# A change to a kernel

A Trainium2 kernel in raw Bass. Each change is traced through the code before it is run; then its result is given, and at the end why.

## The inputs

From the reference program:

~~~python
kernel_name = 'mk_gnn_preln_d4_gnn_r32_2ffb07'
~~~

The reference program's inputs, by name, type and shape:

~~~text
x: float32 [3125, 64]
src: int32 [103125]
dst: int32 [103125]
edge_type_16: int32 [103125]
edge_type_8: int32 [103125]
edge_weight1: float32 [103125, 1]
node_type_4: int32 [3125]
L0_gnn_weight: float32 [8, 64, 64]
L0_gnn_h_bias: float32 [64]
L0_gnn_loop_weight: float32 [64, 64]
L1_gnn_weight: float32 [16, 64, 64]
L2_gnn_weight1: float32 [64, 64]
L2_gnn_weight2: float32 [64, 64]
L3_gnn_Wk: float32 [4, 64, 64]
L3_gnn_Wq: float32 [4, 64, 64]
L3_gnn_Wv: float32 [4, 64, 64]
L3_gnn_Wa: float32 [4, 64, 64]
L3_gnn_rel_att: float32 [4, 8, 16, 16]
L3_gnn_rel_msg: float32 [4, 8, 16, 16]
L3_gnn_rel_pri: float32 [4, 8]
~~~

## The kernel

This version passes the check below. Parts that the changes do not touch are left out, as marked.

~~~python
from contextlib import ExitStack
import concourse.bass as bass
# ... lines 3 to 8 stand in the diff
ACT = mybir.ActivationFunctionType
AX_X = mybir.AxisListType.X
N = 3125
E = 103125
D = 64
NW = -(-N // P)
NP = NW * P
NB = NW + 1
EC = -(-E // P)
# ... lines 18 to 20 left out
T = 832
# ... lines 22 to 25 left out
G = 16
G3 = 8
AW = 68
WPB = 7
# ... lines 30 to 35 stand in the diff
EPS = 1e-5
FAR = 1.0e30
def acc_at(w):
    return (w // WPB) * BANK + (w % WPB) * AW
class Steps:
    def __init__(self, engine, sem):
        self.engine, self.sem, self.done, self.at, self.per = engine, sem, 0, None, 0
    def after(self, instruction):
        self.then(instruction)
        self.wait()
# ... lines 46 to 48 left out
    def wait(self, but=0):
        now = self.done - but if self.at is None else self.at * self.per + (self.done - but)
        self.engine.wait_ge(self.sem, now)
    def enter(self, index, per, first=0):
        self.at, self.per, self.entered = index, per, self.done
        self.done -= first * per
    def leave(self, turns, first=0):
        assert self.done + first * self.per - self.entered == self.per, (self.done, self.entered, self.per)
        self.at, self.done = None, self.entered + self.per * turns
class Group:
    def __init__(self, turn, half):
        self.turn, self.half, self.n = turn, half, turn * 2 + half
    def next(self):
        return Group(self.turn + self.half, 1 - self.half)
    def prev(self):
        return Group(self.turn - (1 - self.half), 1 - self.half)
    def second(self):
        return isinstance(self.n, int) and self.n == 1
def gnn_kernel(nc, x, src, dst, edge_type_16, edge_type_8, edge_weight1, node_type_4, w0, bias0,
# ... lines 68 to 74 stand in the diff
    with ExitStack() as ctx:
        def sb(name, shape, dt=F32):
            return ctx.enter_context(nc.sbuf_tensor(name, shape, dt))
        def sem(name):
            return ctx.enter_context(nc.semaphore(name))
        acc = ctx.enter_context(nc.psum_tensor("acc", [P, ACC_BANKS * BANK], F32))
        work = ctx.enter_context(nc.psum_tensor("work", [P, 4 * BANK], F32))
        def bank(i):
            return work[:, i * BANK:(i + 1) * BANK]
        ident = sb("ident", [P, P])
        identb = sb("identb", [P, P], BF16)
        before = sb("before", [P, P])
        ones = sb("ones", [P, P])
        iota = sb("iota", [P, T])
        iotab = sb("iotab", [P, P], BF16)
        part_i = sb("part_i", [P, 1], I32)
        part = sb("part", [P, 1])
        zeros = sb("zeros", [P, BANK], BF16)
        minus_far = sb("minus_far", [P, 1])
        half = sb("half", [P, 2])
        xs = sb("xs", [P, NW, D])
        hs = sb("hs", [P, NW, D])
# ... lines 97 to 102 stand in the diff
        local = sb("local", [P, T])
        weight = sb("weight", [P, T])
        winrow = sb("winrow", [P, T])
        acc_off = sb("acc_off", [P, T], I32)
        q_off = sb("q_off", [P, T], I32)
# ... lines 108 to 114 stand in the diff
        def cut(n, dt=F32):
            a = scratch[:, spos[0]:spos[0] + n]
            spos[0] += n
            assert spos[0] <= SCRATCH
            return a.bitcast(dt) if dt != F32 else a
        raw_src, raw_dst, raw_t16, raw_t8 = (cut(EC, I32) for _ in range(4))
# ... lines 121 to 123 left out
        win = cut(EC)
        isb = cut(EC)
# ... lines 126 to 128 left out
        pos_i = cut(EC, I32)
        recs_in = cut(EC * REC, I32).rearrange("p (c r) -> p c r", r=REC)
        far_edges = cut((T - EC) * REC, I32).rearrange("p (c r) -> p c r", r=REC)
        spos[0] = 0
        hT2 = cut(NP)
# ... lines 134 to 147 stand in the diff
        cur = sb("cur", [P, 2])
        small = sb("small", [P, 8])
        small_i = sb("small_i", [P, 2], I32)
# ... lines 151 to 157 stand in the diff
        wq_sb = sb("wq_sb", [P, 2, D])
# ... lines 159 to 161 left out
        pri = sb("pri", [D, R3])
# ... lines 163 to 174 stand in the diff
            return a.rearrange("p (g c) -> p g c", c=cols)
# ... lines 176 to 194 left out
        diff = [sb(f"diff{i}", [P, G3 * H]) for i in range(2)]
# ... lines 196 to 202 stand in the diff
        s_clear = sem("s_clear")
# ... lines 204 to 210 left out
        s_tiles = sem("s_tiles")
# ... lines 212 to 217 stand in the diff
        s_unpacked = sem("s_unpacked")
        s_sorted = sem("s_sorted")
        s_recs = [sem(f"s_recs{i}") for i in range(2)]
        s_clear3 = sem("s_clear3")
        s_weights3 = sem("s_weights3")
        s_types = sem("s_types")
        s_free3 = sem("s_free3")
# ... lines 225 to 230 left out
        class Layer:
            def __init__(self, n):
                self.norm = sem(f"l{n}_norm")
                if n != 2:
                    self.turned = sem(f"l{n}_turned")
# ... lines 236 to 248 stand in the diff
            def __init__(self, n):
                self.hots = sem(f"p{n}_hots")
# ... lines 251 to 254 left out
                self.scal = sem(f"p{n}_scal")
# ... lines 256 to 264 left out
        s_msg = sem("s_msg")
# ... lines 266 to 271 stand in the diff
        PAIRS = G3 // 2
        assert NG3 % 2 == 0
        TURNS = T // (2 * G)
# ... lines 275 to 280 stand in the diff
        s_comb, s_added = sem("s_comb"), sem("s_added")
        def store_table(sp, lay, table, width):
            rows = table.rearrange("(w p r) d -> w p (r d)", p=P, r=width // table.shape[1])
            for w in range(NW):
                sp.wait_ge(lay.taken[w % 2], w // 2 + 1)
                sp.dma_start(rows[w], piece(w, width)).then_inc(lay.stored[w % 4], 16)
# ... lines 287 to 290 left out
        def wait_stored(engine, lay):
            for i in range(4):
                engine.wait_ge(lay.stored[i], 16 * ((NW + 3 - i) // 4))
        def finish(sp):
            sp.wait_ge(s_final, 1)
            sp.dma_start(out[0:(NW - 1) * P, :].rearrange("(w p) d -> p w d", p=P), xs[:, 0:NW - 1, :]).then_inc(s_out, 16)
            sp.dma_start(out[(NW - 1) * P:N, :], xs[0:LASTN, NW - 1, :]).then_inc(s_out, 16)
            sp.wait_ge(s_out, 32)
        def load_group(sp, g):
            _, starts = nc.values_load_multi_w_load_instructions(
                start_i[0:1, bass.ds(g.n * G, G)], engines=[sp.engine], min_val=0, max_val=(T - 1) * P,
                skip_runtime_bounds_check_because="starts are sums of counts of edges")
# ... lines 303 to 308 stand in the diff
                for g in range(-(-NW // 4)):
                    n = min(4, NW - 4 * g) * P
                    act.wait_ge(L[0].turned, g + 1)
                    nc.scalar.activation(hT[0:D, g * 4 * P:g * 4 * P + n], bank(g % 2)[0:D, 0:n], ACT.Copy).then_inc(L[0].turned_sb, 1)
            if k == 3:
                for c in range(CHUNKS):
                    n = min(BANK, NP - c * BANK)
                    act.wait_ge(s_kvp, c + 1)
# ... lines 317 to 342 stand in the diff
                if w % 4 == 0 and w >= 8:
# ... lines 344 to 347 left out
        def node_pe(pe, k):
# ... lines 349 to 354 stand in the diff
                last = nc.tensor.matmul(acc[:, b * BANK:(b + 1) * BANK], identb[:, :], zeros[:, :], start=True, stop=False, skip_group_check=True)
            if k == 2:
                return
            pe.wait_ge(lay.norm, 1)
            turn_pe(pe, lay.turned, lay.turned_sb, D, lambda w: hs[:, w, :])
            wts = (w0_sb, w1_sb)[k]
            R = (R0, R1)[k]
            pe.wait_ge(s_weights, 16 * (5 + R0))
            for w in range(NW):
                pe.wait_ge(lay.turned_sb, w // 4 + 1)
                if w == 0:
# ... lines 366 to 403 stand in the diff
                if w % 4 == 0 and w >= 8:
# ... lines 405 to 418 left out
        def norm_dve(dve, steps, k):
            after = steps.after
            def wide(a):
# ... lines 422 to 448 left out
        def take_table(engine, lay, parity, width):
            for w in range(NW):
# ... lines 451 to 453 left out
                if w >= 4:
                    engine.wait_ge(lay.stored[w % 4], 16 * (w // 4))
                o = piece(w, width)
                i = work[:, w % 2 * 2 * BANK:w % 2 * 2 * BANK + width]
                if parity == 0:
                    nc.vector.tensor_copy(o, i).then_inc(lay.taken[0], 1)
                else:
# ... lines 461 to 518 stand in the diff
                a = acc[:, b * BANK:b * BANK + n * AW].rearrange("p (w c) -> p w c", c=AW)[:, :, 0:D]
                if k == 0:
                    ins = nc.vector.tensor_tensor(xs[:, ws, :], xs[:, ws, :], a, ALU.add)
                elif k == 1:
# ... lines 523 to 534 stand in the diff
                    nc.vector.tensor_copy(kvT[:, cols], bank(g % 2)[:, 0:cols.stop - cols.start]).then_inc(s_catT, 1)
                for g in range(-(-NW // 8)):
                    n = min(8, NW - 8 * g)
                    ws = slice(8 * g, 8 * g + n)
                    dve.wait_ge(s_comb, g + 1)
                    after(nc.vector.tensor_tensor(cs[:, ws, :], bank(2 + g % 2)[:, 0:n * D].rearrange("p (w d) -> p w d", d=D),
                                                  hist[:, 1, ws].unsqueeze(2).broadcast_to([P, n, D]), ALU.mult))
                    nc.vector.tensor_tensor(xs[:, ws, :], xs[:, ws, :], cs[:, ws, :], ALU.add).then_inc(s_added, 1)
# ... lines 543 to 549 stand in the diff
                falls_i[0:1, 0:1], engines=[engine.engine], min_val=0, max_val=EC * P,
                skip_runtime_bounds_check_because="it is a count of edges")
            return value
        def scatter_records(pool):
            with pool.Fori(0, EC // (2 * RB)) as it:
                for h in range(2):
                    pool.wait_ge(s_recst, it * 2 + (h + 1))
# ... lines 557 to 562 left out
        def rel3_pe(pe):
            pe.wait_ge(s_weights3, 16 * W3)
            pe.wait_ge(L[1].taken[1], NW // 2)
            for r in range(R3):
                last = nc.tensor.transpose(bank(2)[0:D, r * D:(r + 1) * D], att[:, r, :], ident[0:D, 0:D])
            last.then_inc(s_attp, 1)
            pe.wait_ge(s_attT, 1)
            for r in range(R3):
                last = nc.tensor.matmul(bank(3)[0:D, r * D:(r + 1) * D], attT[:, r, :], attT[:, r, :], start=True, stop=True)
            last.then_inc(s_relp, 1)
# ... lines 573 to 739 left out
            def step(g, first=False, left=2):
                if not first:
                    spread(g.prev(), range(1), g.second())
                if g.half == 0:
                    offsets[:] = load_offsets(pe, q_off, g.next(), (NW - 1) * D, min(left, 2))
                if left > 0:
                    pick(g.next(), offsets[g.half * G3:], first)
                if not first:
                    spread(g.prev(), range(1, 2), g.second())
                pe.wait_ge(s_parts, g.n + 1)
                if not first:
                    pe.wait_ge(s_partsT, g.n)
                nc.tensor.transpose(bank(3).bitcast(BF16)[0:3 * G3 * H, 0:P], a_parts[:, :, :].rearrange("p s c -> p (s c)"), identb[:, :]).then_inc(s_partsp, 1)
                if left > 1:
                    turn(g.next().next(), False)
                if not first:
                    spread(g.prev(), range(2, PAIRS), g.second())
# ... lines 757 to 770 left out
            def step(g, first=False, left=2):
                act.wait_ge(P1.hotT, g.n + 1)
                if not (first or g.second()):
                    act.wait_ge(s_mx, g.n * PAIRS - PAIRS)
                nc.scalar.activation(far[g.half].rearrange("p g e -> p (g e)"), hotT[g.half].rearrange("p g e -> p (g e)"), ACT.Identity,
                                     bias=minus_far[:, :], scale=FAR).then_inc(s_farm, 1)
                act.wait_ge(s_partsp, g.n + 1)
                nc.scalar.activation(partsT[g.half][:, :], bank(3).bitcast(BF16)[0:3 * G3 * H, 0:P], ACT.Copy).then_inc(s_partsT, 1)
                if left > 1:
                    turn(g.next().next(), False)
# ... lines 781 to 847 left out
            def step(g, first=False, left=2):
                if left > 1:
                    front(g.next().next(), False)
                if left > 0:
                    difference(g.next())
                    weigh(g.next())
# ... lines 854 to 880 left out
            def step(g, first=False, left=2):
                if left > 0:
                    pick(g.next(), first)
                if left > 1:
                    turn(g.next().next(), False)
                if g.half == 0:
                    offsets[:] = load_offsets(pe, acc_off, g, acc_at(NW - 1), 2)
                pe.wait_ge(s_hot3, g.n + 1)
                pe.wait_ge(s_msg, g.n + 1)
                pe.sem_inc(pe_held, 1)
                for j in range(G3):
                    last = nc.tensor.matmul(acc[:, bass.ds(offsets[g.half * G3 + j], AW)], hot3[g.half][:, j, :], msg[g.half][:, j, :], start=False, stop=False, skip_group_check=True)
                last.then_inc(s_sum, 1)
# ... lines 894 to 918 left out
            def step(g, first=False, left=2):
                if left > 0:
                    exponential(g.next(), first)
                    widen(g.next(), first)
                if left > 1:
                    turn(g.next().next(), False)
# ... lines 925 to 969 left out
                skip_runtime_bounds_check_because="tiles' windows are below NW")
            return offsets
        def pipeline(engine, step, steps=None, per=0):
# ... lines 973 to 985 left out
        def _(sp):
# ... lines 987 to 998 left out
            with sp.Fori(1, TURNS) as it:
                for h in range(2):
                    sp.wait_ge(s_recs[h], it * (16 * G))
# ... lines 1002 to 1018 stand in the diff
            act.wait_ge(s_clear, 2)
            act.dma_start(xs[:, 0:NW - 1, :], x[0:(NW - 1) * P, :].rearrange("(w p) d -> p w d", p=P)).then_inc(s_nodes, 16)
            act.dma_start(xs[0:LASTN, NW - 1, :], x[(NW - 1) * P:N, :]).then_inc(s_nodes, 16)
            act.dma_start(w0_sb[0:D, :, :], w0.rearrange("r i o -> i r o")).then_inc(s_weights, 16)
            act.dma_start(w1_sb[0:D, :, :], w1.rearrange("r i o -> i r o")).then_inc(s_weights, 16)
# ... lines 1024 to 1029 left out
            for i in range(2):
                rows = slice(i * D, (i + 1) * D)
                for weights, o, cols in ((wk, wkv_sb, slice(0, D)), (wv, wkv_sb, slice(D, P)), (wq, wq_sb, slice(0, D)), (wa, wa_sb, slice(0, D))):
                    act.dma_start(o[rows, :, cols], weights.rearrange("(j i) r c -> i r j c", i=2)[i]).then_inc(s_weights3, 16)
            for h in range(H):
                rows = slice(h * HS, (h + 1) * HS)
# ... lines 1036 to 1043 left out
        def _(pool):
# ... lines 1045 to 1068 left out
            with pool.Else():
                pool.dma_start(records[0:EC * P, :].rearrange("(p c) r -> p (c r)", p=P), recs_in[:, :, :].rearrange("p c r -> p (c r)")).then_inc(s_copied, 16)
# ... lines 1071 to 1077 stand in the diff
        def _(pe):
            pe.wait_ge(s_const, 1)
            node_pe(pe, 0)
            for i in range(2):
                pe.wait_ge(L[0].taken[i], (NW + 1 - i) // 2)
# ... lines 1083 to 1085 left out
            nc.tensor.matmul(work[0:NB, BANK:BANK + 1], totals[:, 0:NB], ones[:, 0:1], start=True, stop=True).then_inc(s_off, 1)
            pe.wait_ge(s_cnt, 1)
# ... lines 1088 to 1105 stand in the diff
            sums_pe(pe)
            output3_pe(pe)
        @block.vector
        def _(dve):
            steps = Steps(dve, s_dve)
            dve.memset(raw_dst[:, LASTP:EC], NW * P).then_inc(s_dve, 1)
            dve.memset(raw_next[:, LASTP - 1:EC], NW * P).then_inc(s_dve, 1)
            for a in (raw_src, raw_t8, raw_t16):
                dve.memset(a[:, LASTP:EC], 0).then_inc(s_dve, 1)
            dve.memset(raw_w[:, LASTP:EC], 0.0).then_inc(s_dve, 1)
            dve.wait_ge(s_dve, 6)
# ... lines 1117 to 1136 stand in the diff
            after(nc.vector.tensor_scalar(half[:, 1:2], half[:, 0:1], 2.0, None, ALU.add))
# ... lines 1138 to 1148 left out
            nc.vector.scalar_tensor_tensor(recs_in[:, :, 0], raw_src, float(R0), raw_t8, ALU.mult, ALU.add)
# ... lines 1150 to 1164 stand in the diff
                for j in range(7):
                    steps.wait(but=min(j, 3))
                    steps.then(nc.vector.tensor_scalar((isb, cum, picked, pos)[j % 4], win, buckets[:, j:j + 1], None, ALU.is_equal, ALU.add,
                                                       accum_out=totals[:, bass.ds(i * 7 + j, 1)]))
# ... lines 1169 to 1189 left out
            for c in range(2):
                cols = slice(c * HALF_T, (c + 1) * HALF_T)
                nc.vector.tensor_copy(winrow[:, cols], work[:, c * BANK:c * BANK + HALF_T])
# ... lines 1193 to 1198 stand in the diff
                after(nc.vector.tensor_tensor(geq[:, :], geq[:, :], local[:, :], ALU.add))
# ... lines 1200 to 1203 left out
            with dve.If(read_falls(dve) > 0):
# ... lines 1205 to 1220 left out
                with dve.Fori(1, EC // (2 * RB)) as it:
                    for h in range(2):
# ... lines 1223 to 1225 left out
                        nc.vector.tensor_copy(stage_rec[h][:, :, :], recs_in[:, bass.ds(it * (2 * RB) + h * RB, RB), :]).then_inc(s_recst, 1)
            for k in range(3):
                if k > 0:
                    norm_dve(dve, steps, k)
                if k < 2:
# ... lines 1231 to 1239 stand in the diff
            maxima_dve(dve, steps)
# ... lines 1241 to 1261 left out
~~~

## The check

Each version is built for the chip and then run in the instruction-level simulator with its race detector on. The run must end, and the outputs must be finite and agree with the reference within bounds. A version can fail by a data race, a semaphore race, a deadlock, NaN or inf, wrong values, a read of memory that it has not written, or a refusal by the build. The simulator fills memory that was never written with NaN and refuses most reads of bytes that still belong to an earlier tile. The race detector takes semaphore waits and drains, with what follows from them, as order. Queue order serves between TensorE's matmuls and transposes, except in the row-tile case below; on another engine it does not order a compute instruction's write after an earlier compute instruction's read, whatever the distance. It also counts as data races, when nothing orders them, two engines on one PSUM bank and 32-partition quadrant, reads included; two matmuls from different row tiles of one tiling mode into one bank and quadrant; and two Pool instructions in which different Q7 cores both read or both write the same 16 partitions, the cores being counted from each operand's start partition. A wait on an engine's compute instruction covers its earlier compute instructions. Most reads of SBUF or PSUM bytes last written under another tensor's name are refused, padding included.

## Change 1, to the kernel above

~~~diff
--- before.py
+++ after.py
@@ -3,6 +3,7 @@
 from concourse import mybir
 P = 128
 F32 = mybir.dt.float32
+F16 = mybir.dt.float16
 BF16 = mybir.dt.bfloat16
 I32 = mybir.dt.int32
 ALU = mybir.AluOpType
@@ -30,6 +31,11 @@
 BANK = 512
 SCRATCH = 17 * T
 ACC_BANKS = -(-NW // WPB)
+SW = -(-NW // 2)
+AC = SW * P
+DW = D + 1
+WIDE = 8
+WB = 4
 R0, R1, R3 = 8, 16, 8
 NT = 4
 H, HS = 4, 16
@@ -68,7 +74,7 @@
                loop0, w1, w2a, w2b, wk, wq, wv, wa, rel_att, rel_msg, rel_pri, out):
     table0 = nc.dram_tensor("table0", [NP * R0, D], F32, kind="Internal").ap()
     table1 = nc.dram_tensor("table1", [NP * R1, D], F32, kind="Internal").ap()
-    table2 = nc.dram_tensor("table2", [NP, D], F32, kind="Internal").ap()
+    counts = nc.dram_tensor("counts", [2 * NW, P, AC], F32, kind="Internal").ap()
     table3 = nc.dram_tensor("table3", [NP * R3, 2 * D], F32, kind="Internal").ap()
     records = nc.dram_tensor("records", [T * P, REC], I32, kind="Internal").ap()
     messages = nc.dram_tensor("messages", [T // G3, P, G3 * D], F32, kind="Internal").ap()
@@ -97,6 +103,11 @@
         cs = sb("cs", [P, NW, D])
         stat = sb("stat", [P, 4, NW])
         hist = sb("hist", [P, 2, NW])
+        need = sb("need", [P, T], I32)
+        ends = sb("ends", [1, NB], I32)
+        iotas = sb("iotas", [P, AC], F16)
+        degp = sb("degp", [P, 2 * SW, NW])
+        junk = sb("junk", [P, P], BF16)
         recs = sb("recs", [P, T, REC], I32)
         row8 = sb("row8", [P, T], I32)
         row16 = sb("row16", [P, T], I32)
@@ -108,7 +119,7 @@
         start_i = sb("start_i", [P, T], I32)
         iota_i = q_off
         digits = sb("digits", [P, 4 * T])
-        src_lo, src_hi, dst_lo, dst_hi = (digits[:, i * T:(i + 1) * T] for i in range(4))
+        keep = [digits[:, i * AC:(i + 1) * AC] for i in range(2)]
         tile_max = digits
         scratch = sb("scratch", [P, SCRATCH])
         spos = [0]
@@ -134,14 +145,14 @@
         typeT = cut(NP)
         hm = [cut(NP), cut(NP)]
         assert spos[0] <= SCRATCH
-        types_i = hm[1].bitcast(I32)
+        types_i = [recs[:, :, :].rearrange("p t r -> p (t r)")[:, 0:N], hm[1].bitcast(I32)[:, 0:N]]
         twice = hm[0].rearrange("p (w c) -> p w c", c=P)
         kvT = sb("kvT", [P, NP])
         q_parts = sb("q_parts", [P, 3, NW * D], BF16)
         hT = kvT
         totals = sb("totals", [P, CB])
         buckets = sb("buckets", [P, 7])
-        hcount = sb("hcount", [P, 2 * NW])
+        srci = sb("srci", [P, G], I32)
         falls = sb("falls", [P, 1])
         falls_i = sb("falls_i", [1, 1], I32)
         offs = sb("offs", [P, NB])
@@ -151,7 +162,7 @@
         geq = sb("geq", [P, T])
         deltab = sb("deltab", [P, P])
         w0_sb = sb("w0_sb", [D + 1, R0, D])
-        w1_sb = sb("w1_sb", [D + 1, R1, D])
+        w1_sb = sb("w1_sb", [D, R1, D])
         loop_sb = sb("loop_sb", [D + 1, D])
         w2_sb = sb("w2_sb", [P, D])
         wkv_sb = sb("wkv_sb", [P, 2, P])
@@ -163,12 +174,15 @@
         att = sb("att", [D, R3, D])
         stage_row = [sb(f"stage_row{i}", [P, RB], I32) for i in range(2)]
         stage_rec = [sb(f"stage_rec{i}", [P, RB, REC], I32) for i in range(2)]
-        stage_f = [sb(f"stage_f{i}", [P, 4, G]) for i in range(2)]
+        stage_f = [sb(f"stage_f{i}", [P, 2, G]) for i in range(2)]
         spos[0] = 0
         hot = [cut(G * P).rearrange("p (g d) -> p g d", d=P) for i in range(2)]
         hotb = [cut(G * P // 2, BF16).rearrange("p (g d) -> p g d", d=P) for i in range(2)]
-        hot_hi = [cut(G * NW // 2, BF16).rearrange("p (g d) -> p g d", d=NW) for i in range(2)]
-        ring = cut(2 * G * AW).rearrange("p (h g c) -> p h g c", h=2, c=AW)
+        wide = [cut(AC // 2, BF16) for i in range(WIDE)]
+        ring = kvT[:, 0:2 * G * D].rearrange("p (h g c) -> p h g c", h=2, c=D)
+        spos[0] = NW * P
+        hext = cut(NW * DW).rearrange("p (w c) -> p w c", c=DW)
+        block_in = [cut(AC) for i in range(5)] + [kvT[:, 0:AC]]
         spos[0] = 0
         def tiles3(cols, dt=F32):
             a = cut(G3 * cols // (2 if dt == BF16 else 1), dt)
@@ -196,7 +210,7 @@
         den = sb("den", [P, NW, H])
         evac = [sb(f"evac{i}", [P, 2 * BANK]) for i in range(2)]
         s_dve, s_pool = sem("s_dve"), sem("s_pool")
-        pool_held, pe_held, dve_held, sp_held = (sem(f"{e}_held") for e in ("pool", "pe", "dve", "sp"))
+        pool_held, pe_held, dve_held, sp_held, act_held = (sem(f"{e}_held") for e in ("pool", "pe", "dve", "sp", "act"))
         s_edges = sem("s_edges")
         s_nodes = sem("s_nodes")
         s_weights = sem("s_weights")
@@ -212,6 +226,7 @@
         s_geq = sem("s_geq")
         s_win = sem("s_win")
         s_starts = sem("s_starts")
+        s_ends = sem("s_ends")
         s_far = sem("s_far")
         s_recst = sem("s_recst")
         s_recout = [sem(f"s_recout{i}") for i in range(2)]
@@ -236,13 +251,13 @@
                     self.turned_sb = sem(f"l{n}_turned_sb")
                     self.made = sem(f"l{n}_made")
                     self.taken = [sem(f"l{n}_taken{i}") for i in range(2)]
-                self.stored = [sem(f"l{n}_stored{i}") for i in range(1 if n == 2 else 4)]
-                self.staged = sem(f"l{n}_staged")
-                self.gathered = [sem(f"l{n}_gathered{i}") for i in range(2)]
-                if n < 3:
-                    self.scal = sem(f"l{n}_scal")
-                    self.hots = sem(f"l{n}_hots")
+                    self.stored = [sem(f"l{n}_stored{i}") for i in range(4)]
+                    self.staged = sem(f"l{n}_staged")
+                    self.gathered = [sem(f"l{n}_gathered{i}") for i in range(2)]
+                if n < 2:
+                    self.tile = sem(f"l{n}_tile")
                     self.summed = sem(f"l{n}_summed")
+                    self.flushed = sem(f"l{n}_flushed")
                 self.done = sem(f"l{n}_done")
         L = [Layer(n) for n in range(4)]
         class Loop3:
@@ -266,6 +281,7 @@
         s_hot3 = sem("s_hot3")
         s_sum = sem("s_sum")
         HALF_T = T // 2
+        ENDS = 3 * BANK + HALF_T
         W3 = 8 + 3 * H
         CHUNKS = -(-NP // BANK)
         NG3 = T // G3
@@ -275,6 +291,11 @@
         s_final, s_out = sem("s_final"), sem("s_out")
         s_var, s_std = sem("s_var"), sem("s_std")
         s_deg, s_degroot = sem("s_deg"), sem("s_degroot")
+        s_block = [sem(f"s_block{i}") for i in range(len(block_in))]
+        s_block_used = sem("s_block_used")
+        s_scal, s_hots, s_wides, s_weighed = sem("s_scal"), sem("s_hots"), sem("s_wides"), sem("s_weighed")
+        s_counts, s_degrees = sem("s_counts"), sem("s_degrees")
+        s_kept = [sem(f"s_kept{i}") for i in range(2)]
         s_taken_acc = sem("s_taken_acc")
         s_identb = sem("s_identb")
         s_cat, s_catp, s_catT = sem("s_cat"), sem("s_catp"), sem("s_catT")
@@ -303,6 +324,16 @@
             for k in range(G):
                 sp.dma_start(recs[:, bass.ds(g.n * G + k, 1), :].rearrange("p o r -> p (o r)"),
                              records[bass.ds(starts[k], P), :]).then_inc(s_recs[g.half], 16)
+        def load_blocks(sp):
+            sp.wait_ge(L[1].done, 1)
+            for i in range(2):
+                sp.wait_ge(s_kept[i], 2 * 16 * ((NW + 1 - i) // 2))
+            nb = len(block_in)
+            for n in range(2 * NW):
+                if n >= nb:
+                    sp.wait_ge(s_block_used, n - nb + 1)
+                cols = (SW, NW - SW)[n % 2] * P
+                sp.dma_start(block_in[n % nb][:, 0:cols], counts[n][:, 0:cols]).then_inc(s_block[n % nb], 16)
         def node_act(act, k):
             roots_act(act, k)
             if k == 0:
@@ -317,26 +348,53 @@
                     nc.scalar.activation(kvT[:, c * BANK:c * BANK + n], bank(2 + c % 2)[:, 0:n], ACT.Copy).then_inc(s_kv, 1)
             if k != 2:
                 take_table(act, L[k], 1, (R0 * D, R1 * D, 0, R3 * 2 * D)[k])
+            if k < 2:
+                counts_act(act, k)
+        def counts_act(act, k):
+            lay = L[k]
+            act.sem_inc(lay.flushed, 1)
+            n_win = (SW, NW - SW)[k]
+            act.wait_ge(s_ends, 1)
+            for w in range(NW):
+                to = keep[w % 2]
+                _, (end,) = nc.values_load_multi_w_load_instructions(
+                    ends[0:1, w:w + 1], engines=[act.engine], min_val=WIDE, max_val=T + WIDE,
+                    skip_runtime_bounds_check_because="ends are counts of tiles, and WIDE")
+                if w >= 2 or k > 0:
+                    act.wait_ge(s_kept[w % 2], 16 * (w // 2 + k * ((NW + 1 - w % 2) // 2)))
+                act.wait_ge(lay.tile, end & 1023)
+                act.sem_inc(act_held, 1)
+                for b in range(-(-n_win // 4)):
+                    n = min(4, n_win - 4 * b) * P
+                    last = nc.scalar.activation(to[:, b * BANK:b * BANK + n], bank(b)[:, 0:n], ACT.Copy)
+                last.then_inc(s_counts, 1)
+                act.wait_ge(s_counts, k * NW + w + 1)
+                for b in range(-(-n_win // 4)):
+                    n = min(4, n_win - 4 * b) * P
+                    last = nc.scalar.activation(bank(b)[:, 0:n], zeros[:, 0:n], ACT.Copy)
+                last.then_inc(lay.flushed, 1)
+                act.dma_start(counts[2 * w + k][:, 0:n_win * P], to[:, 0:n_win * P]).then_inc(s_kept[w % 2], 16)
+                for j in range(n_win):
+                    last = nc.scalar.activation(junk[:, :], to[:, j * P:(j + 1) * P], ACT.Copy, accum_out=degp[:, k * SW + j, w:w + 1])
+                    last.then_inc(s_degrees, 1)
+                    act.wait_ge(s_degrees, k * SW * NW + w * n_win + j + 1)
         def roots_act(act, k):
             act.wait_ge(s_var, k + 1)
             nc.scalar.activation(stat[:, 2, :], stat[:, 1, :], ACT.Sqrt).then_inc(s_std, 1)
             if k == 2:
-                act.wait_ge(s_deg, 1)
-                nc.scalar.activation(stat[:, 3, :], hist[:, 0, :], ACT.Sqrt).then_inc(s_degroot, 1)
-                nc.scalar.activation(stat[:, 2, :], hist[:, 1, :], ACT.Sqrt).then_inc(s_degroot, 1)
+                for i in range(2):
+                    act.wait_ge(s_deg, i + 1)
+                    nc.scalar.activation(stat[:, 3 - i, :], hist[:, i, :], ACT.Sqrt).then_inc(s_degroot, 1)
         def gather_rows(pool, k):
             lay = L[k]
-            table = (table0, table1, table2)[k]
-            if k == 2:
-                pool.wait_ge(lay.stored[0], 16)
-            else:
-                wait_stored(pool, lay)
+            table = (table0, table1)[k]
+            wait_stored(pool, lay)
             with pool.Fori(0, TURNS) as it:
                 for h in range(2):
                     pool.wait_ge(lay.staged, it * 2 + (h + 1))
                     pool.sem_inc(pool_held, 1)
                     for j in range(G):
-                        pool.indirect_dma_start(ring[:, h, j, 0:D], None, table,
+                        pool.indirect_dma_start(ring[:, h, j, :], None, table,
                                                 bass.IndirectOffsetOnAxis(stage_row[h][:, j:j + 1], 0)).then_inc(lay.gathered[h], 16)
         def turn_pe(pe, turned, turned_sb, n_rows, source):
             for w in range(NW):
@@ -349,6 +407,7 @@
             lay = L[k]
             if k > 0:
                 pe.wait_ge(s_taken_acc, k)
+                pe.wait_ge(L[k - 1].flushed, NW + 1)
             else:
                 pe.wait_ge(s_identb, 1)
             for b in range(ACC_BANKS):
@@ -366,38 +425,66 @@
                     pe.wait_ge(lay.turned_sb, -(-NW // 4))
                 if w >= 2:
                     pe.wait_ge(lay.taken[w % 2], w // 2)
-                lhsT = hT[0:D + 1, w * P:(w + 1) * P]
+                rows = slice(0, D + 1 - k)
+                lhsT = hT[rows, w * P:(w + 1) * P]
                 for c in range(R * D // BANK):
-                    last = nc.tensor.matmul(bank((w % 2) * 2 + c), lhsT, wts[:, c * 8:(c + 1) * 8, :].rearrange("i r o -> i (r o)"), start=True, stop=True)
+                    last = nc.tensor.matmul(bank((w % 2) * 2 + c), lhsT, wts[rows, c * 8:(c + 1) * 8, :].rearrange("i r o -> i (r o)"), start=True, stop=True)
                 last.then_inc(lay.made, 1)
                 if k == 0:
                     nc.tensor.matmul(acc[:, acc_at(w):acc_at(w) + D], lhsT, loop_sb[:, :], start=False, stop=False, skip_group_check=True)
         def edge_pe(pe, k):
             lay = L[k]
-            pe.sem_inc(lay.summed, 2)
-            if k < 2:
-                pe.wait_ge(lay.taken[0], (NW + 1) // 2)
-                nc.tensor.matmul(work[:, 0:BANK], identb[:, :], zeros[:, :], start=True, stop=False, skip_group_check=True)
+            n_win = (SW, NW - SW)[k]
+            first = k * 2 * TURNS
+            pe.sem_inc(lay.summed, 1)
+            for i in range(2):
+                pe.wait_ge(lay.taken[i], (NW + 1 - i) // 2)
+            for b in range(4):
+                last = nc.tensor.matmul(bank(b), identb[:, :], zeros[:, :], start=True, stop=False, skip_group_check=True)
+            last.then_inc(lay.tile, WIDE)
             with pe.Fori(0, TURNS) as it:
                 for h in range(2):
                     at = it * (2 * G) + h * G
+                    _, needs = nc.values_load_multi_w_load_instructions(
+                        need[0:1, bass.ds(at, G)], engines=[pe.engine], min_val=1, max_val=NW,
+                        skip_runtime_bounds_check_because="tiles' windows are below NW")
+                    pe.wait_ge(s_hots, it * 2 + (first + h + 1))
+                    pe.sem_inc(pe_held, 1)
+                    for j in range(G):
+                        if j % WB == 0:
+                            pe.wait_ge(s_wides, it * (2 * G // WB) + ((first + h) * G + j) // WB + 1)
+                            pe.sem_inc(pe_held, 1)
+                        pe.wait_ge(lay.flushed, needs[j] & 31)
+                        pe.sem_inc(pe_held, 1)
+                        for s in range(n_win):
+                            last = nc.tensor.matmul(bank(s // 4)[:, s % 4 * P:(s % 4 + 1) * P], wide[(h * G + j) % WIDE][:, s * P:(s + 1) * P], hotb[h][:, j, :],
+                                                    start=False, stop=False, skip_group_check=True)
+                        last.then_inc(lay.tile, 1)
                     _, offs_ = nc.values_load_multi_w_load_instructions(
                         acc_off[0:1, bass.ds(at, G)], engines=[pe.engine], min_val=0, max_val=acc_at(NW - 1),
                         skip_runtime_bounds_check_because="tiles' windows are below NW")
-                    pe.wait_ge(lay.hots, it * 2 + (h + 1))
-                    pe.sem_inc(pe_held, 1)
-                    pe.wait_ge(lay.gathered[h], (it + 1) * (16 * G))
+                    pe.wait_ge(s_weighed, it * 2 + (first + h + 1))
                     pe.sem_inc(pe_held, 1)
                     for j in range(G):
-                        last = nc.tensor.matmul(acc[:, bass.ds(offs_[j], D)], hot[h][:, j, :], ring[:, h, j, 0:D],
+                        last = nc.tensor.matmul(acc[:, bass.ds(offs_[j], D)], hot[h][:, j, :], ring[:, h, j, :],
                                                 start=False, stop=False, skip_group_check=True)
-                        if k < 2:
-                            last = nc.tensor.matmul(work[:, k * NW:(k + 1) * NW], hotb[h][:, j, :], hot_hi[h][:, j, :],
-                                                    start=False, stop=False, skip_group_check=True)
                     last.then_inc(lay.summed, 1)
+            stop_acc(lay)
+        def stop_acc(lay):
             for b in range(ACC_BANKS):
                 last = nc.tensor.matmul(acc[:, b * BANK:b * BANK + 1], identb[:, :], zeros[:, 0:1], start=False, stop=True, skip_group_check=True)
             last.then_inc(lay.done, 1)
+        def dense_pe(pe):
+            pe.wait_ge(L[2].norm, 1)
+            nb = len(block_in)
+            for n in range(2 * NW):
+                w, i = n // 2, n % 2
+                pe.wait_ge(s_block[n % nb], 16 * (n // nb + 1))
+                for j in range((SW, NW - SW)[i]):
+                    last = nc.tensor.matmul(acc[:, acc_at(w):acc_at(w) + DW], block_in[n % nb][:, j * P:(j + 1) * P], hext[:, i * SW + j, :],
+                                            start=False, stop=False, skip_group_check=True)
+                last.then_inc(s_block_used, 1)
+            stop_acc(L[2])
         def combine_pe(pe):
             pe.wait_ge(s_cat, 1)
             for w in range(NW):
@@ -461,58 +548,69 @@
                     nc.scalar.activation(o, i, ACT.Copy).then_inc(lay.taken[w % 2], 1)
         def degrees_dve(dve, steps):
             after = steps.after
-            after(nc.vector.tensor_scalar(hist[:, :, :].rearrange("p a w -> p (a w)"), hcount[:, :], 1.0, None, ALU.max))
+            dve.wait_ge(s_degrees, NW * NW)
+            after(nc.vector.tensor_reduce(hist[:, 0, :], degp[:, 0:NW, :], AX_X, ALU.add))
+            after(nc.vector.tensor_scalar(hist[:, 0, :], hist[:, 0, :], 1.0, None, ALU.max))
             dve.sem_inc(s_deg, 1)
-            dve.wait_ge(s_degroot, 2)
+            dve.wait_ge(s_degroot, 1)
             after(nc.vector.reciprocal(hist[:, 0, :], stat[:, 3, :]))
-            after(nc.vector.reciprocal(hist[:, 1, :], stat[:, 2, :]))
+            nc.vector.memset(hext[:, :, D:DW], 1.0)
             after(nc.vector.tensor_tensor(hs[:, :, :], hs[:, :, :], hist[:, 0, :].unsqueeze(2).broadcast_to([P, NW, D]), ALU.mult))
-            after(nc.vector.tensor_scalar(row16[:, :], row8[:, :], 3, None, ALU.arith_shift_right))
+            after(nc.vector.tensor_copy(hext[:, :, 0:D], hs[:, :, :]))
             dve.sem_inc(L[2].norm, 1)
         def edge_dve(dve, steps, k):
             lay = L[k]
-            rows = (row8, row16, row16)[k]
-            with dve.Fori(0, TURNS) as it:
-                for h in range(2):
-                    at = it * (2 * G) + h * G
-                    dve.wait_ge(lay.summed, it * 2 + (h + 1))
+            first = k * 2 * TURNS
+            rows = (row8, row16)[k]
+            def stage(g):
+                ts = bass.ds(g.n * G, G)
+                dve.wait_ge(lay.summed, g.n)
+                dve.sem_inc(dve_held, 1)
+                if k == 0:
+                    dve.wait_ge(s_recs[g.half], (g.turn + 1) * (16 * G))
                     dve.sem_inc(dve_held, 1)
-                    if k == 0:
-                        dve.wait_ge(s_recs[h], (it + 1) * (16 * G))
+                    nc.vector.tensor_copy(row8[:, ts], recs[:, ts, 0])
+                    nc.vector.tensor_copy(row16[:, ts], recs[:, ts, 1])
+                    nc.vector.tensor_copy(weight[:, ts], recs[:, ts, 2].bitcast(F32))
+                    nc.vector.scalar_tensor_tensor(local[:, ts], winrow[:, ts], -float(P), recs[:, ts, 3], ALU.mult, ALU.add).then_inc(s_unpacked, 1)
+                    dve.wait_ge(s_unpacked, g.n + 1)
+                    dve.sem_inc(dve_held, 1)
+                nc.vector.tensor_copy(stage_row[g.half][:, 0:G], rows[:, ts]).then_inc(lay.staged, 1)
+            def step(g, left=1):
+                ts = bass.ds(g.n * G, G)
+                nc.vector.tensor_scalar(srci[:, :], row16[:, ts], 4, None, ALU.arith_shift_right).then_inc(s_scal, 1)
+                nc.vector.tensor_tensor(hotb[g.half][:, :, :], iotab[:, :].unsqueeze(1).broadcast_to([P, G, P]),
+                                        local[:, ts].unsqueeze(2).broadcast_to([P, G, P]), ALU.is_equal).then_inc(s_scal, 1)
+                dve.wait_ge(s_scal, g.n * 3 + (first * 3 + 2))
+                dve.sem_inc(dve_held, 1)
+                nc.vector.tensor_copy(hot[g.half][:, :, :], hotb[g.half][:, :, :]).then_inc(s_hots, 1)
+                nc.vector.tensor_scalar(stage_f[g.half][:, 0, :], srci[:, :], -float(k * AC), None, ALU.add).then_inc(s_scal, 1)
+                dve.wait_ge(s_scal, g.n * 3 + (first * 3 + 3))
+                dve.sem_inc(dve_held, 1)
+                for j in range(G):
+                    if j % WB == 0:
+                        dve.wait_ge(lay.tile, g.n * G + j + WB)
                         dve.sem_inc(dve_held, 1)
-                        ts = bass.ds(at, G)
-                        nc.vector.tensor_copy(row8[:, ts], recs[:, ts, 0])
-                        nc.vector.tensor_copy(row16[:, ts], recs[:, ts, 1])
-                        nc.vector.tensor_copy(weight[:, ts], recs[:, ts, 2].bitcast(F32))
-                        nc.vector.scalar_tensor_tensor(local[:, ts], winrow[:, ts], -float(P), recs[:, ts, 3], ALU.mult, ALU.add).then_inc(s_unpacked, 1)
-                        dve.wait_ge(s_unpacked, it * 2 + (h + 1))
-                        dve.sem_inc(dve_held, 1)
-                    nc.vector.tensor_copy(stage_row[h][:, 0:G], rows[:, bass.ds(at, G)]).then_inc(lay.staged, 1)
-                    if k < 2:
-                        nc.vector.tensor_copy(stage_f[h][:, 1, :], weight[:, bass.ds(at, G)])
-                        nc.vector.tensor_copy(stage_f[h][:, 2, :], (src_lo, dst_lo)[k][:, bass.ds(at, G)])
-                        nc.vector.tensor_copy(stage_f[h][:, 3, :], (src_hi, dst_hi)[k][:, bass.ds(at, G)])
-                    nc.vector.tensor_copy(stage_f[h][:, 0, :], local[:, bass.ds(at, G)]).then_inc(lay.scal, 1)
-                    dve.wait_ge(lay.scal, it * 2 + (h + 1))
-                    for j in range(G):
-                        if k < 2:
-                            last = nc.vector.tensor_scalar(hot[h][:, j, :], iota[:, 0:P], stage_f[h][:, 0, j:j + 1],
-                                                           stage_f[h][:, 1, j:j + 1], ALU.is_equal, ALU.mult)
-                            last = nc.vector.tensor_scalar(hotb[h][:, j, :], iotab[:, :], stage_f[h][:, 2, j:j + 1], None, ALU.is_equal)
-                        else:
-                            last = nc.vector.tensor_scalar(hot[h][:, j, :], iota[:, 0:P], stage_f[h][:, 0, j:j + 1], None, ALU.is_equal)
-                    if k < 2:
-                        last = nc.vector.tensor_tensor(hot_hi[h][:, :, :], iota[:, 0:NW].unsqueeze(1).broadcast_to([P, G, NW]),
-                                                       stage_f[h][:, 3, :].unsqueeze(2).broadcast_to([P, G, NW]), ALU.is_equal)
-                    last.then_inc(lay.hots, 1)
+                    if j == G // 2 and left:
+                        stage(g.next())
+                    last = nc.vector.tensor_scalar(wide[(g.half * G + j) % WIDE], iotas[:, :], stage_f[g.half][:, 0, j:j + 1], None, ALU.is_equal)
+                    if j % WB == WB - 1:
+                        last.then_inc(s_wides, 1)
+                dve.wait_ge(lay.gathered[g.half], (g.turn + 1) * (16 * G))
+                dve.sem_inc(dve_held, 1)
+                nc.vector.tensor_tensor(ring[:, g.half, :, :], ring[:, g.half, :, :], weight[:, ts].unsqueeze(2).broadcast_to([P, G, D]), ALU.mult).then_inc(s_weighed, 1)
+            stage(Group(0, 0))
+            with dve.Fori(0, TURNS - 1) as it:
+                step(Group(it, 0))
+                step(Group(it, 1))
+            step(Group(TURNS - 1, 0))
+            step(Group(TURNS - 1, 1), left=0)
             dve.wait_ge(lay.done, 1)
         def update_dve(dve, steps, k):
             after = steps.after
             lay = L[k]
-            if k == 0:
-                nc.vector.tensor_copy(hcount[:, 0:NW], work[:, 0:NW])
-            if k == 1:
-                nc.vector.tensor_copy(hcount[:, NW:2 * NW], work[:, NW:2 * NW])
+            if k == 2:
+                dve.wait_ge(lay.done, 1)
             for b in range(ACC_BANKS):
                 n = min(WPB, NW - WPB * b)
                 ws = slice(WPB * b, WPB * b + n)
@@ -523,12 +621,16 @@
                     ins = nc.vector.scalar_tensor_tensor(xs[:, ws, :], a, 0.0, xs[:, ws, :], ALU.max, ALU.add)
                 else:
                     nc.vector.tensor_tensor(cat[:, ws, D:P], a, hs[:, ws, :], ALU.mult)
+                    nc.vector.tensor_scalar(hist[:, 1, ws], acc[:, b * BANK:b * BANK + n * AW].rearrange("p (w c) -> p w c", c=AW)[:, :, D], 1.0, None, ALU.max)
                     ins = nc.vector.tensor_copy(cat[:, ws, 0:D], a)
                 after(ins)
             dve.sem_inc(s_taken_acc, 1)
             if k == 2:
                 dve.sem_inc(s_cat, 1)
+                dve.sem_inc(s_deg, 1)
                 types_dve(dve, steps, 1)
+                dve.wait_ge(s_degroot, 2)
+                after(nc.vector.reciprocal(hist[:, 1, :], stat[:, 2, :]))
                 for g in range(-(-NW // 4)):
                     cols = slice(g * 4 * P, min(4 * g + 4, NW) * P)
                     dve.wait_ge(s_catp, g + 1)
@@ -543,7 +645,7 @@
                 dve.wait_ge(s_added, -(-NW // 8))
         def types_dve(dve, steps, n):
             dve.wait_ge(s_types, 16 * n)
-            steps.after(nc.vector.tensor_copy(typeT[:, 0:N], types_i[:, 0:N]))
+            steps.after(nc.vector.tensor_copy(typeT[:, 0:N], types_i[n - 1]))
             steps.after(nc.vector.memset(typeT[:, N:NP], -1.0))
         def read_falls(engine):
             _, (value,) = nc.values_load_multi_w_load_instructions(
@@ -1002,17 +1104,15 @@
                     sp.sem_inc(sp_held, 1)
                     load_group(sp, Group(it, h))
             store_table(sp, L[1], table1, R1 * D)
-            sp.wait_ge(L[2].norm, 1)
-            sp.dma_start(table2.rearrange("(w p) d -> p w d", p=P), hs[:, :, :]).then_inc(L[2].stored[0], 16)
-            def types():
-                sp.dma_start(types_i[:, 0:N], node_type_4.partition_broadcast(P)).then_inc(s_types, 16)
-            sp.wait_ge(s_free3, 1)
-            types()
+            def types(n):
+                sp.dma_start(types_i[n], node_type_4.partition_broadcast(P)).then_inc(s_types, 16)
+            types(0)
+            load_blocks(sp)
             store_table(sp, L[3], table3, R3 * 2 * D)
             scores_sp(sp)
             sums_sp(sp)
-            sp.wait_ge(s_free3, 2)
-            types()
+            sp.wait_ge(s_free3, 1)
+            types(1)
             finish(sp)
         @block.scalar
         def _(act):
@@ -1071,7 +1171,7 @@
                 pool.wait_ge(s_copied, 16)
             pool.wait_ge(s_far, 16)
             pool.sem_inc(s_sorted, 1)
-            for k in range(3):
+            for k in range(2):
                 gather_rows(pool, k)
             scores_pool(pool)
         @block.tensor
@@ -1088,18 +1188,20 @@
             nc.tensor.matmul(work[:, 2 * BANK:2 * BANK + NB], small[0:NB, 0:1].broadcast_to([NB, P]), before[0:NB, 0:NB], start=True, stop=True)
             nc.tensor.matmul(work[0:NB, 3 * BANK:3 * BANK + 1], before[0:NB, 0:NB], small[0:NB, 1:2], start=True, stop=True).then_inc(s_tiles, 1)
             pe.wait_ge(s_geq, 1)
+            nc.tensor.matmul(work[0:1, ENDS:ENDS + NB], small[0:NB, 2:3], ident[0:NB, 0:NB], start=True, stop=True)
             for c in range(2):
                 cols = slice(c * HALF_T, (c + 1) * HALF_T)
                 nc.tensor.matmul(work[:, c * BANK:c * BANK + HALF_T], deltab[0:NW, 0:P], geq[0:NW, cols], start=True, stop=True)
                 last = nc.tensor.matmul(work[:, (2 + c) * BANK:(2 + c) * BANK + HALF_T], small[0:NW, 4:5].broadcast_to([NW, P]), geq[0:NW, cols], start=True, stop=True)
             last.then_inc(s_win, 1)
             pe.wait_ge(s_starts, 2)
-            for k in range(3):
+            for k in range(2):
                 if k > 0:
                     node_pe(pe, k)
-                if k == 2:
-                    rel3_pe(pe)
                 edge_pe(pe, k)
+            node_pe(pe, 2)
+            rel3_pe(pe)
+            dense_pe(pe)
             combine_pe(pe)
             node3_pe(pe)
             scores_pe(pe)
@@ -1117,20 +1219,17 @@
             dve.sem_inc(s_clear, 1)
             dve.memset(xs[:, NW - 1, :], 0.0).then_inc(s_dve, 1)
             dve.memset(loop_sb[D:D + 1, :], 0.0).then_inc(s_dve, 1)
-            dve.memset(w1_sb[D:D + 1, :, :], 0.0).then_inc(s_dve, 1)
             dve.memset(hT[D:D + 1, :], 1.0).then_inc(s_dve, 1)
-            dve.memset(src_hi[:, EC:T], -1.0).then_inc(s_dve, 1)
-            dve.memset(src_lo[:, EC:T], 0.0).then_inc(s_dve, 1)
-            dve.memset(dst_hi[:, EC:T], -1.0).then_inc(s_dve, 1)
-            dve.memset(dst_lo[:, EC:T], 0.0).then_inc(s_dve, 1)
-            dve.wait_ge(s_dve, 14)
+            dve.wait_ge(s_dve, 9)
             dve.sem_inc(s_clear, 1)
-            steps.done = 14
+            steps.done = 9
             after = steps.after
             dve.wait_ge(s_const, 1)
             after(nc.vector.tensor_copy(iota[:, :], iota_i[:, :]))
             after(nc.vector.tensor_copy(part[:, :], part_i[:, :]))
             after(nc.vector.tensor_copy(iotab[:, :], iota[:, 0:P]))
+            after(nc.vector.tensor_copy(iotas[:, 0:T], iota[:, :]))
+            after(nc.vector.tensor_scalar(iotas[:, T:AC], iota[:, 0:AC - T], float(T), None, ALU.add))
             after(nc.vector.tensor_copy(identb[:, :], ident[:, :]))
             after(nc.vector.memset(minus_far[:, :], -FAR))
             after(nc.vector.tensor_scalar(half[:, 0:1], part[:, :], float(D), None, ALU.is_ge))
@@ -1150,15 +1249,6 @@
             nc.vector.scalar_tensor_tensor(recs_in[:, :, 1], raw_src, float(R1), raw_t16, ALU.mult, ALU.add)
             nc.vector.tensor_copy(recs_in[:, :, 2].bitcast(F32), raw_w)
             after(nc.vector.tensor_copy(recs_in[:, :, 3], raw_dst))
-            after(nc.vector.tensor_copy(dst_hi[:, 0:EC], win))
-            after(nc.vector.tensor_scalar(pos_i, raw_dst, P - 1, None, ALU.bitwise_and))
-            after(nc.vector.tensor_copy(dst_lo[:, 0:EC], pos_i))
-            after(nc.vector.tensor_scalar(pos_i, raw_src, P - 1, None, ALU.bitwise_and))
-            after(nc.vector.tensor_copy(src_lo[:, 0:EC], pos_i))
-            after(nc.vector.tensor_scalar(pos_i, raw_src, 7, None, ALU.arith_shift_right))
-            after(nc.vector.tensor_copy(src_hi[:, 0:EC], pos_i))
-            after(nc.vector.tensor_scalar(isb, win, float(NW), 1000.0, ALU.is_equal, ALU.mult))
-            after(nc.vector.tensor_tensor(src_hi[:, 0:EC], src_hi[:, 0:EC], isb, ALU.add))
             with dve.Fori(0, CB // 7) as i:
                 steps.enter(i, 8)
                 after(nc.vector.tensor_copy(buckets[:, :], iota[:, bass.ds(i * 7, 7)]))
@@ -1193,6 +1283,10 @@
                 after(nc.vector.scalar_tensor_tensor(geq[:, cols], iota[:, cols], float(P), work[:, (2 + c) * BANK:(2 + c) * BANK + HALF_T], ALU.mult, ALU.add))
             after(nc.vector.tensor_copy(start_i[:, :], geq[:, :]))
             dve.sem_inc(s_starts, 1)
+            nc.vector.tensor_scalar(ends[:, 0:NW - 1], work[0:1, ENDS:ENDS + NW - 1], float(WIDE), None, ALU.add)
+            nc.vector.memset(ends[:, NW - 1:NB], T + WIDE)
+            after(nc.vector.tensor_scalar(need[:, :], winrow[:, :], 1.0, None, ALU.add))
+            dve.sem_inc(s_ends, 1)
             after(nc.vector.tensor_scalar(geq[:, :], winrow[:, :], float(AW), None, ALU.mult))
             for b in range(1, ACC_BANKS):
                 after(nc.vector.tensor_scalar(local[:, :], winrow[:, :], float(WPB * b), float(BANK - WPB * AW), ALU.is_ge, ALU.mult))
@@ -1231,9 +1325,9 @@
                     table_dve(dve, steps, k)
                 else:
                     degrees_dve(dve, steps)
-                    dve.sem_inc(s_free3, 1)
                     rel3_dve(dve, steps)
-                edge_dve(dve, steps, k)
+                if k < 2:
+                    edge_dve(dve, steps, k)
                 update_dve(dve, steps, k)
             node3_dve(dve, steps)
             scores_dve(dve, steps)
~~~

### Trace

1. The diff in order.
- Constants: SW=13, AC=1664, DW=65, WIDE=8, WB=4. DRAM `table2` becomes `counts` [50,128,1664].
- New SBUF: `need`, `ends`, `iotas` (F16), `degp`, `junk`, `srci`. `keep` lies over `digits`, and `types_i[0]` over `recs`.
- `w1_sb` loses its row D. Scratch is recut into `hot`, `hotb`, `wide`. `ring` moves into `kvT`, and `hext` and `block_in` are added.
- Semaphores: `tile`, `flushed`, `s_ends`, `s_block*`, `s_scal`, `s_hots`, `s_wides`, `s_weighed`, `s_counts`, `s_degrees`, `s_kept`.
- `load_blocks` (SP), `counts_act` (ACT), split `roots_act`, two gather layers.
- `node_pe` waits `flushed`. `edge_pe` counts into `work`. `dense_pe` replaces the third edge pass.
- `degrees_dve`, `edge_dve`, `update_dve` are rewritten. Types loading changes, `ends` and `need` are set up, and the digit code and five memsets go.

2. Scratch bounds. `hot` takes 2*2048=4096, `hotb` 2*1024=2048, `wide` 8*832=6656, ending at 12800 of 14144. `hext` is 3200..4825, then five blocks of 1664 reach 13145. `ring` needs 2048 of `kvT`'s 3200. `keep` is 3328, exactly `digits`. The SBUF growth is about 9 KiB; the total cannot be formed from the printed allocations.

3. Startup count. Six memsets, then `xs`, `loop_sb`, `hT` make 9, matching `steps.done = 9`. Row D of `w1_sb` is no longer needed, because `rows = slice(0, D + 1 - k)` gives 64 rows at k=1. That also permits `ring` to destroy the ones row of `hT` during layer 0.

4. Does a gather overwrite `hT` while TensorE reads it? Pool calls `wait_stored`, whose stores follow `taken`, which follows `made`. The k=0 loop matmul comes after `made`, but only w=24's lacks a later `made`; it reads columns 3072 up, outside `ring`. Closed.

5. `ends` and `need`. The new matmul writes `work[0:1, 1952:1978]`, inside bank 3 (1536..2047). The later `start=True` matmul to columns 1536..1951 clears bits, not data, as the Trainium skill's PSUM page says. DVE reads after `s_win`. `after(...)` on `need` covers `ends` and the memset before `sem_inc(s_ends)`. PE reads `need` after `s_starts` 2, incremented later still. What `small[:, 2]` holds is in left-out lines; nothing printed contradicts a cumulative tile end.

6. The `wide` ring. `tile` begins at 8. DVE at group g, tile j waits 16g+j+4, so 16g+j-4 tiles have finished. The slots written last served tiles 16g+j-8..16g+j-5. Group 0, j=0 needs 4 and has 8. Group 51, j=12 needs 832, meaning 824 finished; the slots last held 820..823. Exact.

7. `summed` begins at 1 and `stage(g)` waits g.n, so groups through g-2 are complete. `stage(g)` runs in the middle of step g-1, before step g writes `hotb[half]` and `hot[half]`, last used at g-2. `stage_row` and `ring` follow the same wait. The last thing group g-2 needs from DVE is `weighed` g-2, issued at the end of step g-2, and its `flushed` waits follow earlier tiles, so no cycle arises there.

8. Counters. `s_scal` gains three per step: waits are 3g+2 and 3g+3 at k=0, and 156 is added at k=1 (52 steps). `s_wides` gains four per step: PE at it=25, h=1, j=12 waits 200+7+1=208, the layer's total. At k=1, `first`=52 adds 208. `s_hots` and `s_weighed` are one per step. `srci` is rewritten after its reader was covered by 3g+3. The same-engine rewrite of `stage_f` after the wide reads of g-2 is covered by step g-1's `s_scal` wait.

9. Can ACT and TensorE meet in a `work` bank? `flushed` is 1 at first, and a tile of window v waits v+1, so v windows have been flushed. ACT waits `tile` for the end of w, so all of w's matmuls have finished and those of w+1 are held. ACT waits `s_counts` before zeroing the banks. Zero writes leave the set written bits alone, so the next `start=False` matmul adds onto zero. At w=24 the wait is 840, and 840 & 1023 = 840. `node_pe` waits 26 = 1+25 before reusing the banks. Closed.

10. `keep` reuse. At w=2, k=0 the wait is 16. At k=1, w=0 it is 16*13, and at w=1 16*12. `junk` is ordered by every `s_degrees` wait. Counts reach 325 in layer 0 and 325+300=625=NW*NW, the degree wait. An empty window would leave ACT's read of its own zero write without a PE wait between; about 33 edges per node makes that no realistic case.

11. Mathematics. The count matmul gives rows source, columns destination. Its row sum is the out-degree in `degp[:, 13k+j, w]`, with indices 0..24. `dense_pe` uses the block as lhsT and `hext` as rhs: destination rows, with column 64 the in-degree. Padded and foreign edges have `local` outside 0..127, hence zero in `hotb`. Source indices to 1663 are exact in fp16. The per-edge weight, formerly in `hot`, is multiplied into `ring`.

12. Blocks. SP waits `L[1].done` and `s_kept` at 416 and 384, all stores. n=6 waits `s_block_used` 1. PE at n=49 waits 16*9 on block 1 (n=1,7,...,49 are nine loads). Odd n moves 1536 columns and reads twelve blocks. The overwritten `hot`, `hotb`, `wide` and `ring` readers precede `done`. `hext` is written by DVE after that same `done`. `typeT` overlies `hext` but is written after `L[2].done`.

13. Types. `types(0)` writes `recs` after `store_table` of layer 1, which follows layer 0's last unpack. It stays under the name `recs`. One `s_free3` increment and one wait level are removed together.

14. Could `roots_act(2)` deadlock? ACT now stays until `s_deg` 2, given after `dense_pe`. DVE needs only `s_degroot` 1 earlier, which ACT gives. `rel3_pe` waits `s_attT`; its setter is left out, but `rel3_dve` stands as its partner and no ACT part is printed. In `update_dve`, `s_deg` 2 precedes the `s_degroot` 2 wait, so the printed part has no cycle.

15. Forecast: the riskiest new access is ACT reading and zeroing the `work` banks between TensorE groups. It is closed by `act.wait_ge(lay.tile, end & 1023)` against `pe.wait_ge(lay.flushed, needs[j] & 31)`. The remaining doubt lies in space and left-out lines; a pass is expected.

Verdict before the run: it passes the check (chance of passing: 73 in 100).

### Result

The version passed the check. It also gave the right result on a Trainium2 chip.

## Why change 1 passed

A near version failed with a data race:

~~~text
RaceCondition: Single-core race (core 0)
WRITE(scratch) without proper synchronization with prior op WRITE(scratch) that updates s_block2 to 128, but this WRITE only waited on s_block2 >= 112. Both are SDMA packets (numbered per (queue, engine) ring, over the whole run, in the order their producers registered them): prior is packets on HWDGE queue of SP (qSPDynamicHW) engines 0,1,2,3,4,5,6,7,8,9,10,11,12,13,14,15 (#938 on engine 0); current is packets on HWDGE queue of SP (qSPDynamicHW) engines 0,1,2,3,4,5,6,7,8,9,10,11,12,13,14,15 (#944 on engine 0): same ring (engine 0), but no packet from #938 up to (not including) #944 carries DM [cut]
[cut]
~~~

From that version to this one (the hunks that bear on the fault; 2 others are left out):

~~~diff
--- before.py
+++ after.py
@@ -146,5 +146,5 @@
         hm = [cut(NP), cut(NP)]
         assert spos[0] <= SCRATCH
-        types_i = hm[1].bitcast(I32)
+        types_i = [recs[:, :, :].rearrange("p t r -> p (t r)")[:, 0:N], hm[1].bitcast(I32)[:, 0:N]]
         twice = hm[0].rearrange("p (w c) -> p w c", c=P)
         kvT = sb("kvT", [P, NP])
@@ -646,5 +646,5 @@
         def types_dve(dve, steps, n):
             dve.wait_ge(s_types, 16 * n)
-            steps.after(nc.vector.tensor_copy(typeT[:, 0:N], types_i[:, 0:N]))
+            steps.after(nc.vector.tensor_copy(typeT[:, 0:N], types_i[n - 1]))
             steps.after(nc.vector.memset(typeT[:, N:NP], -1.0))
         def read_falls(engine):
@@ -1105,14 +1105,13 @@
                     load_group(sp, Group(it, h))
             store_table(sp, L[1], table1, R1 * D)
+            def types(n):
+                sp.dma_start(types_i[n], node_type_4.partition_broadcast(P)).then_inc(s_types, 16)
+            types(0)
             load_blocks(sp)
-            def types():
-                sp.dma_start(types_i[:, 0:N], node_type_4.partition_broadcast(P)).then_inc(s_types, 16)
-            sp.wait_ge(s_free3, 1)
-            types()
             store_table(sp, L[3], table3, R3 * 2 * D)
             scores_sp(sp)
             sums_sp(sp)
-            sp.wait_ge(s_free3, 2)
-            types()
+            sp.wait_ge(s_free3, 1)
+            types(1)
             finish(sp)
         @block.scalar
@@ -1327,5 +1326,4 @@
                 else:
                     degrees_dve(dve, steps)
-                    dve.sem_inc(s_free3, 1)
                     rel3_dve(dve, steps)
                 if k < 2:
~~~

The easiest place to break was the first types load against the block loads. `hm[1]` is scratch columns 9600..12799, so 3125 types reach 12724. Blocks 2, 3 and 4 occupy 8153..9816, 9817..11480 and 11481..13144.

The near version issued `types()` into `hm[1]` after `load_blocks(sp)`, guarded only by `sp.wait_ge(s_free3, 1)`, which `degrees_dve` precedes and no block load does. Block 2 is loaded at n=2,8,...,44, eight times, which gives 128. SP's last `s_block_used` wait, at n=49, is 44, so n=43 was used; that implies n=38, or 112. This is the message's pair, 128 against 112. The later write is the types DMA: the loads n=45 to n=49 fill other blocks, and it is SP's next write that overlaps block 2. The rule, from the check and the skill's DMA page: the same ring does not order one DMA's write after an earlier DMA's write; a completion wait does.

Here `types(0)` fills `recs` before `load_blocks(sp)`. `store_table` of layer 1 has by then waited for `taken`, which DVE gives after its layer 0 reads of `recs`. The types reach `hm[1]` only through `types(1)`, which SP issues after `sums_sp(sp)` and the wait for `s_free3` (setter left out). The `& 1023` and `& 31` edits bear on none of this.

The trace in hindsight. The forecast was right. Steps 12 and 13 decided it: 13 gives the order that protects `recs`, from `store_table` back to the last unpack. Neither compares `hm[1]` with blocks 2 to 4, the overlap that raced in the near version, so the main risk was closed only in part. Step 10 leaves an empty window to the size of the data, yet the `s_degrees` waits after the zero writes already order them before the next read. Step 5 rests on the left-out writer of `small[:, 2]`, and step 14 on the left-out `s_attT` setter. For this run the pass settles both, and step 15's doubt about space.

To carry over. When a change recuts scratch for new DMA buffers, compare their column ranges with every older view of the same tensor that a DMA writes, and find the completion wait that covers the last load into each overlapping buffer.
